# A change to a kernel

A Trainium2 kernel in raw Bass. Each change is traced through the code before it is run; then its result is given, and at the end why.

## The inputs

From the reference program:

~~~python
kernel_name = 'mk_adj_ffn_d2_adj_r2_13e86f'
~~~

The reference program's inputs, by name, type and shape:

~~~text
x: float32 [128, 128, 128]
adj: int32 [128, 128]
L0_gnn_W: float32 [128, 128]
L0_gnn_a: float32 [256, 1]
L0_ffn_gamma: float32 [128]
L0_ffn_beta: float32 [128]
L0_ffn_Wr: float32 [128, 8]
L0_ffn_br: float32 [8]
L0_ffn_W1: float32 [8, 128, 256]
L0_ffn_b1: float32 [8, 256]
L0_ffn_W2: float32 [8, 256, 128]
L0_ffn_b2: float32 [8, 128]
L1_gnn_W: float32 [128, 128]
L1_gnn_a: float32 [256, 1]
L1_ffn_router_w: float32 [32, 128]
L1_ffn_router_b: float32 [32]
L1_ffn_W1: float32 [32, 128, 32]
L1_ffn_b1: float32 [32, 32]
L1_ffn_W2: float32 [32, 32, 128]
L1_ffn_b2: float32 [32, 128]
~~~

## The kernel

This version passes the check below. Parts that the changes do not touch are left out, as marked.

~~~python
from contextlib import ExitStack
import concourse.bass as bass
from concourse import mybir
F32 = mybir.dt.float32
BF16 = mybir.dt.bfloat16
I32 = mybir.dt.int32
U32 = mybir.dt.uint32
ALU = mybir.AluOpType
ACT = mybir.ActivationFunctionType
AX = mybir.AxisListType
P = 128
NGRAPH = 128
G = 4
T = G * P
NG = NGRAPH // G
NTOK = NGRAPH * P
E0, H0 = 8, 256
E1, H1 = 32, 32
EPS = 1e-5
SLOPE = (0.2, 0.01)
# ... lines 21 to 38 stand in the diff
NX, NS, ND = 7, 10, 4
APART = 6
def first_of_two(n):
    return 0 if n % NS < (n - APART) % NS else 1
BATCH = [[(2 * b, 2) for b in range(NG // 2)] for l in range(2)]
ORDER = [(l * NG + g, k) for l in range(2) for g, k in BATCH[l]]
# ... lines 45 to 53 left out
RB = 4 * G
LOGITS = (T - G * E0, T - G * E1)
def program(nc, x, adj, W_0, a_0, gamma, beta, Wr, br, W1_0, b1_0, W2_0, b2_0,
            W_1, a_1, rw, rb, W1_1, b1_1, W2_1, b2_1, out):
    with ExitStack() as ctx:
        def sb(name, shape, dt=F32):
            return ctx.enter_context(nc.sbuf_tensor(name, shape, dt))
        sems = {}
        def sem(name):
            if name not in sems:
                sems[name] = ctx.enter_context(nc.semaphore(name))
            return sems[name]
        def after(eng, name, n, per=1, k=None):
            if n >= 0:
                eng.wait_ge(sem(name), per * n + (per if k is None else k))
        bank = [ctx.enter_context(nc.psum_tensor(f"bank{i}", [P, T], F32)) for i in range(8)]
        TP, XP, HB, SM = bank[0], bank[1], bank[4], bank[7]
        SB, AB = bank[2:4], bank[5:7]
        xs0 = nc.dram_tensor("xs0", [DUMMY[0] + P, ROW], F32, kind="Internal").ap()
        xs1 = nc.dram_tensor("xs1", [DUMMY[1] + P, ROW], F32, kind="Internal").ap()
        xs = (xs0, xs1)
        x2d = nc.dram_tensor("x2d", [NTOK, XW], F32, kind="Internal").ap()
        wpd = nc.dram_tensor("wpd", [NB[0] * P, PW], F32, kind="Internal").ap()
# ... lines 77 to 86 left out
        codes = sb("codes", [P, NB[0]])
# ... lines 88 to 101 left out
        wrc = [sb("wrc0", [P, E0]), sb("wrc1", [P, E1])]
        cl = [sb("cl0", [P, E0]), sb("cl1", [P, E1])]
        brrow = sb("brrow", [P, E0])
        rw_row = sb("rw_row", [E1, P])
        rwT = sb("rwT", [P, E1])
# ... lines 107 to 113 stand in the diff
        iota = sb("iota", [P, E1 + 1])
        tcoli = sb("tcoli", [P, 2], I32)
        tcol = sb("tcol", [P, 2])
        regi = sb("regi", [P, E1 // 2], I32)
        regf = sb("regf", [P, E1 // 2])
        first = [sb(f"first{l}", [P, NB[l] // 2, 2]) for l in range(2)]
# ... lines 120 to 124 left out
        xT = sb("xT", [P, T])
        x1T = sb("x1T", [P, T])
# ... lines 127 to 133 left out
        hg = [sb(f"hg{s}", [P, T]) for s in range(3)]
# ... lines 135 to 139 left out
        pt = sb("pt", [P, T])
# ... lines 141 to 145 left out
        staged = sb("staged", [P, NS, G, ROW + 1])
        stag = [staged[:, s, :, :] for s in range(NS)]
# ... lines 148 to 151 left out
        ma = sb("ma", [P, RB])
        mb = sb("mb", [P, RB])
        k1 = sb("k1", [P, RB])
        k2 = sb("k2", [P, RB])
        sd = sb("sd", [P, RB])
# ... lines 157 to 162 stand in the diff
        posoh = sb("posoh", [P, RB * NB[0]])
        dst = [sb(f"dst{s}", [P, RB], U32) for s in range(ND)]
        cnt = sb("cnt", [P, E1])
        cnti = sb("cnti", [P, E1], I32)
        ntsh = sb("ntsh", [P, E1], I32)
        cum = [sb(f"cum{s}", [P, 2 * E1]) for s in range(2)]
        ge = sb("ge", [P, 2, E1])
        gc = sb("gc", [P, 2, E1])
        bk = sb("bk", [P, 2])
        start = sb("start", [P, 2])
        off = sb("off", [P, 2])
        ohb = sb("ohb", [P, 2, E1])
        rb_ = sb("rb_", [P, E1])
        rbs = sb("rbs", [P, 2])
        sgs = sb("sgs", [P, 2])
        ta = sb("ta", [P, 2])
        tb = sb("tb", [P, 2])
        tc = sb("tc", [P, 2])
# ... lines 181 to 189 stand in the diff
            adj_i = raw("adj_i", [P, P], I32)
            adj_f = raw("adj_f", [P, P])
            arow = raw("arow", [P, 2, 2, P])
            wprod = raw("wprod", [P, 2, 2, P])
# ... lines 194 to 196 left out
            v1raw = raw("v1raw", [P, E1 * H1])
        NXI, NW, NO = 20, 6, 14
        with ExitStack() as first_mixture:
            def fm(name, shape):
                return first_mixture.enter_context(nc.sbuf_tensor(name, shape, F32))
# ... lines 202 to 208 left out
            ob = fm("ob", [P, NO, XW])
            st2 = [fm(f"st2_{s}", [P, 6]) for s in range(2)]
            mv2 = [fm(f"mv2_{s}", [P, 2, 2]) for s in range(2)]
            ve2 = fm("ve2", [P, 2])
# ... lines 213 to 225 stand in the diff
                skip_runtime_bounds_check_because="the table is made from counts of rows")[1]
        def column(engine, l, k, t, top):
            n = min(8, NTILE[l] - t)
            return numbers(engine, tab[l][2 * k + t // P:2 * k + t // P + 1, t % P:t % P + n], top)
# ... lines 230 to 232 left out
        vflat = vt[:, :, :].rearrange("p e c -> p (e c)")
# ... lines 234 to 237 left out
        def _(sp):
            def const(name, dst_, src):
                sp.dma_start(dst_, src).then_inc(sem(name), 16)
            def load(n):
# ... lines 242 to 256 stand in the diff
            for l, a in enumerate((a_0, a_1)):
                const("graph_in", arow[:, l, :, :], a.rearrange("(o k f) u -> o k (f u)", o=1, k=2).broadcast_to([P, 2, P]))
            const("adj_in", adj_i[:, :], adj)
            load(1)
            const("route_in", gcol[:, :], gamma.rearrange("(p u) -> p u", u=1))
            const("route_in", bcol[:, :], beta.rearrange("(p u) -> p u", u=1))
            const("route_in", wr_sb[:, :], Wr)
            const("route_in", brrow[:, :], br.rearrange("(u e) -> u e", u=1).broadcast_to([P, E0]))
            const("route_in", rw_row[:, :], rw)
            const("route_in", cl[1][:, :], rb.rearrange("(u e) -> u e", u=1).broadcast_to([P, E1]))
            const("w1_in", w1raw[:, :].rearrange("p (e h) -> p e h", e=E0), W1_0.rearrange("e d h -> d e h"))
            const("w1_in", b1row[:, :], b1_0.rearrange("e (c p) -> (e c) p", c=2))
            for n in range(2, NX):
                load(n)
            for c in range(2):
                const("w2_in", w2s[:, c * E0 * P:(c + 1) * E0 * P].rearrange("p (e d) -> p e d", e=E0),
                      W2_0[:, c * P:(c + 1) * P, :].rearrange("e p d -> p e d"))
# ... lines 274 to 282 stand in the diff
            pairs = [(a, b) for a in range(E0) for b in range(a + 1, E0)]
            for n in range(NX, NG):
                load(n)
                if n == NX + 1:
                    sp.wait_ge(sem("w1c"), 1)
                    sp.wait_ge(sem("spare"), 4)
                for k in range(max(2 * (n - NX - 1), 0), min(2 * (n - NX - 1) + 2, len(pairs))):
# ... lines 290 to 296 stand in the diff
            for t in range(NTILE[0]):
                if t >= NXI:
                    sp.wait_ge(*rows_out(t - NXI))
                if t % 8 == 0:
                    row = column(mybir.EngineType.SP, 0, 0, t, DUMMY[0])
                    wrow = column(mybir.EngineType.SP, 0, 1, t, (NB[0] - 1) * P)
                sp.dma_start(xi[t % NXI][:, :], xs0[bass.ds(row[t % 8], P), :]).then_inc(sem(f"tile_in{t % NXI}"), 16)
                after(sp, "gelu", t - NW)
                sp.dma_start(wt[t % NW][:, :], wpd[bass.ds(wrow[t % 8], P), :]).then_inc(sem(f"wt_in{t % NW}"), 16)
            for t in range(NTILE[0] - 15, NTILE[0], 2):
# ... lines 307 to 313 stand in the diff
                j, q = divmod(t, 4)
                if q == 0 and j >= NXQ:
                    sp.wait_ge(sem(f"stored{(j - NXQ) % NOQ}"), 16 * G * ((j - NXQ) // NOQ + 1))
                if t % 8 == 0:
                    row = column(mybir.EngineType.SP, 1, 0, t, DUMMY[1])
                sp.dma_start(xq[j % NXQ][:, q, :], xs1[bass.ds(row[t % 8], P), :]).then_inc(sem(f"tile_in{j % NXQ}"), 16)
            for s in range(NOQ):
                uses = sum(1 for j in range(QUADS) if j % NOQ == s)
                sp.wait_ge(sem(f"stored{s}"), 16 * G * uses)
        @block.gpsimd
        def _(pool):
# ... lines 325 to 333 left out
            def spreads(l, i):
# ... lines 335 to 338 left out
                if enters:
                    after(pool, "xn_g", n + 1 - NS)
                if leaves:
                    m = n - 5
                    s = m % NS
                    if m >= NS:
                        pool.wait_ge(sem(f"scattered{s}"), 16 * G * (m // NS))
# ... lines 346 to 349 left out
                pool.tensor_tensor(ve[:, own], v, e, ALU.add).then_inc(sem("var_eps"), 1)
# ... lines 351 to 375 left out
            pool.iota(regi[:, :], pattern=[[REGION, E1 // 2]], base=0, channel_multiplier=0).then_inc(sem("iotas"), 1)
# ... lines 377 to 382 left out
            pool.memset(pad[:, ID:ID + 1].bitcast(I32), NOWHERE).then_inc(sem("pad"), 1)
            pool.memset(vt[:, :, :], 0.0).then_inc(sem("vt_zero"), 1)
# ... lines 385 to 393 left out
            def graph_layer(l):
# ... lines 395 to 400 left out
                for i in range(max(leave) + 1):
                    if (0, 5)[l] <= i < NG + 5:
                        spreads(l, i)
                    if l == 0 and i == 3:
                        pool.wait_ge(sem("b2_in"), 16)
                        pool.tensor_scalar(b2s[:, :], b2raw[:, :], -1.0, None, ALU.add).then_inc(sem("b2_less"), 1)
# ... lines 407 to 417 left out
            for j in range(len(TWOS) + 1):
                if j < len(TWOS):
# ... lines 420 to 422 left out
                    pool.tensor_tensor(ve2[:, 0:k], mv2[j % 2][:, 0:k, 1], eps[:, 0, 0:k], ALU.add).then_inc(sem("x2_ve"), 1)
# ... lines 424 to 431 left out
            for j in range(QUADS):
                after(pool, "oq", j)
                for q in range(4):
                    pool.indirect_dma_start(out=orow, out_offset=bass.IndirectOffsetOnAxis(
                        ap=xq[j % NXQ][:, q, ID:ID + 1].bitcast(U32), axis=0),
                        in_=oq[j % NOQ][:, q, :], in_offset=None, bounds_check=NTOK - 1,
                        oob_is_err=False).then_inc(sem(f"stored{j % NOQ}"), 16)
        @block.vector
        def _(dve):
            links = [0]
            def link(op):
                op.then_inc(sem("link"), 1)
                links[0] += 1
                dve.wait_ge(sem("link"), links[0])
            def settled():
                dve.wait_ge(sem("link"), links[0])
            def mark(op):
                op.then_inc(sem("link"), 1)
                links[0] += 1
                return op
# ... lines 452 to 463 left out
            def spread_parts(i):
# ... lines 465 to 474 left out
                def three():
                    settled()
                    after(dve, "var_eps", i)
                    dve.scalar_tensor_tensor(var[:, own], sm[:, own], 1.0 / P, qm[:, own], ALU.mult, ALU.add).then_inc(sem("moments"), 1)
# ... lines 479 to 485 left out
            dve.tensor_scalar(cmat[:, :], ident[:, :], -1.0 / P, None, ALU.add)
            for l in range(2):
                w = wraw[l][:, 0:P].unsqueeze(1).broadcast_to([P, 2, P])
                link(dve.tensor_tensor(wprod[:, l, :, :], w, arow[:, l, :, :], ALU.mult))
                last = dve.reduce_sum(wraw[l][:, P:P + 2], wprod[:, l, :, :], AX.X)
# ... lines 491 to 493 left out
            dve.tensor_scalar(mask[0][:, :], adj_f[:, :], 0.0, MASKED, ALU.is_le, ALU.mult)
            dve.tensor_scalar(mask[1][:, :], adj_f[:, :], 0.0, MASKED, ALU.is_equal, ALU.mult).then_inc(sem("mask"), 1)
            dve.wait_ge(sem("wcat_ps"), 1)
            for l in range(2):
                o = l * (P + 2)
                dve.tensor_copy(wcat[l][:, :], SM[:, o:o + P])
                dve.tensor_copy(wa1[l][:, :], SM[:, o + P:o + P + 1].broadcast_to([P, P]))
                last = dve.tensor_copy(wa2[l][:, :], SM[:, o + P + 1:o + P + 2].broadcast_to([P, P]))
            last.then_inc(sem("wcat"), 1)
            def routing_weights(part):
                if part == 0:
                    dve.wait_ge(sem("route_in"), 16 * 6)
                    link(dve.tensor_scalar(gk[:, :], gcol[:, :], (1.0 + EPS) ** -0.5, None, ALU.mult))
                    dve.tensor_scalar(wrg[:, :], wr_sb[:, :], gk[:, 0:1], None, ALU.mult).then_inc(sem("gk"), 1)
# ... lines 508 to 510 left out
                else:
                    dve.wait_ge(sem("wrc_ps"), 1)
                    dve.tensor_copy(wrc[0][:, :], SM[:, 0:E0])
                    dve.tensor_copy(wrc[1][:, :], SM[:, E0:E0 + E1])
                    dve.tensor_tensor(cl[0][:, :], SM[:, E0 + E1:E0 + E1 + E0], brrow[:, :], ALU.add).then_inc(sem("wrc"), 1)
# ... lines 516 to 532 stand in the diff
                link(dve.memset(shift[:, :, 1], -(P - 1.0)))
            def expert_weights(part):
                if part == 0:
                    link(dve.memset(bdiag[:, :, :], 0.0))
                    for k in range(E0 * 2):
                        last = dve.tensor_copy(bdiag[:, k, k:k + 1], bcol[:, 0:1])
                    last.then_inc(sem("bdiag"), 1)
                elif part == 3:
                    dve.wait_ge(sem("w1_in"), 16 * 2)
                    dve.tensor_scalar(w1g[:, :], w1raw[:, :], gk[:, 0:1], None, ALU.mult).then_inc(sem("w1g"), 1)
                elif part == 1:
                    dve.wait_ge(sem("b1_ps"), 1)
                    dve.tensor_tensor(b1t[:, :], AB[1][0:E0 * 2, 0:P], b1row[:, :], ALU.add).then_inc(sem("b1t"), 1)
# ... lines 546 to 561 left out
            def residual(n):
                l = n // NG
                after(dve, "er", n)
                if n >= NS:
                    dve.wait_ge(sem(f"scattered{n % NS}"), 16 * G * (n // NS))
                to = stag[n % NS][:, :, 0:P]
                if l == 0:
                    link(dve.scalar_tensor_tensor(qq[:, :, :], ee[:, :, :], 1.0, xb[n % NX][:, :, 0:P], ALU.min, ALU.add))
                    dve.tensor_tensor(to, qq[:, :, :], rl[:, :, :], ALU.add).then_inc(sem("x1"), 1)
                else:
                    dve.tensor_tensor(to, xb[n % NX][:, :, 0:P], rl[:, :, :], ALU.add).then_inc(sem("x1"), 1)
            def scores(n):
# ... lines 574 to 577 left out
                dve.scalar_tensor_tensor(nm[:, :], nmax[:, :], SLOPE[l], nmax[:, :], ALU.mult, ALU.min).then_inc(sem("nm"), 1)
            def ge3(t, k, E):
                return t[:, 0:k * G * E].rearrange("p (g e) -> p g e", e=E)
            def logits(n):
# ... lines 582 to 586 left out
                dve.tensor_tensor(ge3(lgb, k, E)[:, o:o + G, :], SM[:, LOGITS[n // NG]:LOGITS[n // NG] + G * E].rearrange("p (g e) -> p g e", g=G),
                                  stag[n % NS][:, :, RS:RS + 1].broadcast_to([P, G, E]), ALU.mult).then_inc(sem("lg"), 1)
            def wide(c, k, E):
                return c[:, 0:k * G].unsqueeze(2).broadcast_to([P, k * G, E])
            def rows(t, k, E):
                return t[:, 0:E].unsqueeze(1).broadcast_to([P, k * G, E])
            def best(src, k, E, r, m, key):
                a, c = ge3(la, k, E), ge3(lk, k, E)
                link(dve.reduce_max(m[:, 0:k * G], src, AX.X))
                link(dve.tensor_tensor(a, src, wide(m, k, E), ALU.is_ge))
                link(dve.tensor_tensor(c, a, rows(r, k, E), ALU.mult))
                link(dve.reduce_max(key[:, 0:k * G], c, AX.X))
            def first0(b, k):
                E = E0
                L = ge3(lg, k, E)
                link(dve.tensor_tensor(L, ge3(lgb, k, E), rows(cl[0], k, E), ALU.add))
                best(L, k, E, powers, ma, k1)
            def second0(b, k):
                E = E0
                L = ge3(lg, k, E)
                link(dve.tensor_tensor(ge3(la, k, E), rows(powers, k, E), wide(k1, k, E), ALU.is_equal))
                link(dve.scalar_tensor_tensor(L, ge3(la, k, E), -1e38, L, ALU.mult, ALU.add))
                best(L, k, E, powers, mb, k2)
            def pair0(b, k):
                w = k * G
                mark(dve.tensor_tensor(ka[:, 0:w], k1[:, 0:w], k2[:, 0:w], ALU.add))
                dve.tensor_tensor(sd[:, 0:w], k1[:, 0:w], k2[:, 0:w], ALU.is_gt)
                after(dve, "th", b - 1)
                mark(dve.tensor_tensor(hd[:, 0:w], ma[:, 0:w], mb[:, 0:w], ALU.subtract))
                settled()
                dve.scalar_tensor_tensor(hd[:, 0:w], sd[:, 0:w], 0.5, hd[:, 0:w], ALU.subtract, ALU.mult).then_inc(sem("hd"), 1)
                after(dve, "rank_ps", b - 1)
                dve.tensor_tensor(ge3(oh, k, NB[0]), rows(codes, k, NB[0]), wide(ka, k, NB[0]), ALU.is_equal).then_inc(sem("oh"), 1)
            def route1(b, k):
                E = E1
                link(dve.tensor_tensor(ge3(lg, k, E), ge3(lgb, k, E), rows(cl[1], k, E), ALU.add))
# ... lines 623 to 628 stand in the diff
                B = NB[l]
                after(dve, "rank_ps", b)
                r = SM[:, 0:(w + 1) * B].rearrange("p (g e) -> p g e", e=B)
                old, new = base[b % 2], base[(b + 1) % 2]
                dve.tensor_tensor(new[:, 0:B], old[:, 0:B], r[:, w, :], ALU.add).then_inc(sem("base"), 1)
                dve.tensor_tensor(ge3(pos, k, B), r[:, 0:w, :], old[:, 0:B].unsqueeze(1).broadcast_to([P, w, B]),
                                  ALU.add).then_inc(sem("ranks_read"), 1)
                if l == 0:
                    after(dve, "th", b)
                    h = 0
                    while h < k:
                        s = (g + h) % NS
                        run = min(k - h, NS - s)
                        t = th[:, h * G:(h + run) * G].rearrange("p (r g) -> p r g", g=G)
# ... lines 643 to 648 stand in the diff
                    for m in range(ORDER[b - ND][0], sum(ORDER[b - ND])):
                        dve.wait_ge(sem(f"scattered{m % NS}"), 16 * G * (m // NS + 1))
                with nc.allow_low_precision(reason="row numbers are whole and below 2**24"):
                    dve.reduce_sum(dst[b % ND][:, 0:w], ge3(posoh, k, B), AX.X,
                                   apply_absolute_value=True).then_inc(sem("dst"), 1)
                after(dve, "base", b)
            def tile_table(l):
                B = NB[l]
                end = base[len(BATCH[0]) % 2 if l == 0 else len(ORDER) % 2][:, 0:B]
# ... lines 658 to 667 stand in the diff
                link(dve.tensor_copy(cum[0][:, E1:E1 + B], ntsh[:, 0:B]))
                for k in range(5):
                    a, d = cum[k % 2], cum[(k + 1) % 2]
                    link(dve.tensor_tensor(d[:, E1:E1 + B], a[:, E1:E1 + B], a[:, E1 - 2 ** k:E1 - 2 ** k + B], ALU.add))
                c = cum[1][:, E1:E1 + B].unsqueeze(1).broadcast_to([P, 2, B])
                link(dve.tensor_tensor(ge[:, :, 0:B], tcol[:, :].unsqueeze(2).broadcast_to([P, 2, B]), c, ALU.is_ge))
# ... lines 674 to 690 stand in the diff
                last = dve.tensor_scalar(tabf[l][:, 1, :], bk[:, :], float((P, VW)[l]), None, ALU.mult)
                if l == 0:
                    link(dve.tensor_scalar(ta[:, :], bk[:, :], 7.0, None, ALU.is_ge))
                    for thr in (13.0, 18.0, 22.0, 25.0, 27.0):
                        link(dve.scalar_tensor_tensor(ta[:, :], bk[:, :], thr, ta[:, :], ALU.is_ge, ALU.add))
                    dve.tensor_scalar(tabf[0][:, 2, :], ta[:, :], float(P), None, ALU.mult)
                    link(dve.tensor_scalar(tb[:, :], ta[:, :], -0.5, 7.5, ALU.mult, ALU.add))
                    link(dve.tensor_tensor(tb[:, :], tb[:, :], ta[:, :], ALU.mult))
                    link(dve.tensor_tensor(tc[:, :], bk[:, :], tb[:, :], ALU.subtract))
                    link(dve.scalar_tensor_tensor(td[:, :], tc[:, :], 1.0, ta[:, :], ALU.add, ALU.add))
                    last = dve.tensor_scalar(tabf[0][:, 3, :], td[:, :], float(P), None, ALU.mult)
# ... lines 702 to 704 left out
                dve.tensor_copy(tab[l][0:n, :], SM[0:n, 0:P]).then_inc(sem("table"), 1)
            def graph_layer(l):
                at = 0 if l == 0 else len(BATCH[0])
                for i in range(NG + 8):
# ... lines 709 to 732 left out
                    if i == 4:
                        dve.tensor_copy(base[at % 2][:, 0:NB[l]],
                                        first[l][:, :, :].rearrange("p a b -> p (a b)")).then_inc(sem("base0"), 1)
# ... lines 736 to 766 left out
            def scaled(t):
                dve.wait_ge(sem(f"tile_in{t % NXI}"), 16 * (t // NXI + 1))
                after(dve, "xn_ps", t - 2)
                dve.tensor_scalar(xn[t % 2][:, :], xi[t % NXI][:, 0:P], xi[t % NXI][:, RS:RS + 1], None,
                                  ALU.mult).then_inc(sem("xn"), 1)
            experts = [[], []]
            def biased(t, h):
# ... lines 774 to 778 left out
                dve.scalar_tensor_tensor(to, b2s[:, bass.ds(experts[h][t % 8], P)], x[:, (WLO, WHI)[h]:(WLO, WHI)[h] + 1],
                                         x[:, 0:P] if h == 0 else to, ALU.mult, ALU.add).then_inc(sem("biased"), 1)
            scaled(0)
            dve.wait_ge(sem("b2_less"), 1)
            for i in range(NTILE[0] + 5):
# ... lines 784 to 797 left out
                if 0 <= t < NTILE[0]:
# ... lines 799 to 802 left out
                    dve.scalar_tensor_tensor(ya[t % 2][:, :], YB[t % 2][:, 0:P], xi[s][:, WLO:WLO + 1], xr[t % 3][:, :],
                                             ALU.mult, ALU.add).then_inc(sem("ya"), 1)
                if 0 <= i - 3 < NTILE[0]:
                    biased(i - 3, 0)
                if 0 <= t < NTILE[0]:
                    after(dve, "ya", t)
                    dve.scalar_tensor_tensor(ob[:, t % NO, 0:P], YB[t % 2][:, P:2 * P], xi[s][:, WHI:WHI + 1], ya[t % 2][:, :],
                                             ALU.mult, ALU.add).then_inc(sem("l2_read"), 1)
                if 0 <= i - 3 < NTILE[0]:
# ... lines 812 to 820 left out
            for i in range(QUADS + 2):
                j = i
                if j < QUADS:
                    dve.wait_ge(sem(f"tile_in{j % NXQ}"), 16 * (len(range(j % NXQ, NTILE[0], NXI)) + 4 * (j // NXQ + 1)))
                    after(dve, "xq_ps", j - 1)
                    dve.tensor_tensor(xnq[:, :, :], xq[j % NXQ][:, :, 0:P],
# ... lines 827 to 836 stand in the diff
            act.wait_ge(sem("ident"), 1)
            act.activation(identb[:, :], ident[:, :], ACT.Copy).then_inc(sem("identb"), 1)
            def spare(k):
                after(act, "spare_ps", k)
                if k < 4:
# ... lines 842 to 849 stand in the diff
                    n = l * NG + i
                    if 0 <= i - 1 < NG:
                        after(act, "tx_ps", n - 1)
                        after(act, "s_ps", n - 2)
                        act.activation(xT[:, :], TP[:, :], ACT.Copy).then_inc(sem("xT"), 1)
# ... lines 855 to 858 left out
                    if 0 <= i - 2 < NG:
# ... lines 860 to 863 left out
                        for q in range(G):
                            act.activation(p1[:, q, :], S[:, q, :], ACT.Exp, bias=nm[:, q:q + 1])
                            last = act.activation(p2[:, q, :], S[:, q, :], ACT.Exp, bias=nm[:, q:q + 1], scale=SLOPE[l])
# ... lines 867 to 869 left out
                    if 0 <= i - 4 < NG:
# ... lines 871 to 874 left out
                        for q in range(G):
# ... lines 876 to 878 left out
                            last = act.activation(rl[:, q, :], z, ACT.Relu, scale=rinv[m % 3][:, q:q + 1])
                        last.then_inc(sem("er"), 1)
                    if 0 <= i - 5 < NG:
                        after(act, "x1_ps", n - 5)
                        after(act, "lg_ps", n - 6)
                        act.activation(x1T[:, :], XP[:, :], ACT.Copy).then_inc(sem("x1T"), 1)
                    if i < NG:
# ... lines 886 to 889 left out
                        for q in range(G):
                            inverse = stag[n % NS][:, q, RA:RA + 1] if l == 0 else xb[n % NX][:, q, P:XW]
                            last = act.activation(xs_[:, q, :], xb[n % NX][:, q, 0:P], ACT.Copy, scale=inverse)
                        last.then_inc(sem("xn_g"), 1)
                    if 0 <= i - 1 < NG:
# ... lines 895 to 897 left out
                        act.activation(hg[m % 3][:, :], HB[:, :], ACT.Copy).then_inc(sem("hg"), 1)
                    if 0 <= i - 2 < NG:
                        after(act, "pt_ps", n - 2)
                        after(act, "att_ps", n - 3)
# ... lines 902 to 908 stand in the diff
            for t in range(NTILE[0]):
                after(act, "l1", t)
                after(act, "l2", t - 2)
                for j in range(4):
                    c = (j // 2) * EW + H0 + j % 2
                    last = act.activation(hT[t % 2][:, j, :], HID[t % 2][:, j, :], ACT.Gelu, bias=wt[t % NW][:, c:c + 1])
                last.then_inc(sem("gelu"), 1)
# ... lines 916 to 937 stand in the diff
            for i in range(QUADS + 1):
                if 2 <= i + 1 < QUADS:
                    copies(i + 1)
                if i < QUADS:
                    after(act, "xq_ps", i)
                    after(act, "hq_ps", i - 1)
                    act.activation(xnqT[:, :], TQ[:, :], ACT.Copy).then_inc(sem("xnqT"), 1)
# ... lines 945 to 949 left out
        def _(pe):
            pe.wait_ge(sem("wraw"), 1)
            for l in range(2):
                last = pe.matmul(SM[:, l * (P + 2):(l + 1) * (P + 2)], cmat[:, :], wraw[l][:, :], start=(l == 0), stop=(l == 1),
                                 skip_group_check=True)
            last.then_inc(sem("wcat_ps"), 1)
            pe.wait_ge(sem("identb"), 1)
            def routing_weights(part):
# ... lines 958 to 963 left out
                pe.matmul(SM[:, 0:E0], cmat[:, :], wrg[:, :], start=True, stop=False, skip_group_check=True)
                pe.matmul(SM[:, E0:E0 + E1], cmat[:, :], rwT[:, :], start=False, stop=False, skip_group_check=True)
                pe.matmul(SM[:, E0 + E1:E0 + E1 + E0], bcol[:, 0:1].broadcast_to([P, P]), wr_sb[:, :], start=False, stop=True,
                          skip_group_check=True).then_inc(sem("wrc_ps"), 1)
# ... lines 968 to 978 left out
            def spare(k):
                if k < 4:
                    pe.wait_ge(sem("w1g"), 1)
                    pe.matmul(TP[:, :], cmat[:, :], w1g[:, k * T:(k + 1) * T], start=True, stop=True).then_inc(sem("spare_ps"), 1)
# ... lines 983 to 990 left out
            def graph_layer(l):
                E = (E0, E1)[l]
                B = NB[l]
                for i in range(NG + 8):
                    n = l * NG + i
                    if 0 <= i - 1 < NG:
# ... lines 997 to 1002 left out
                        for q in range(G):
                            c = slice(q * P, (q + 1) * P)
                            last = pe.matmul(HB[:, c], xT[:, c], wcat[l][:, :], start=(q == 0), stop=(q == G - 1),
                                             skip_group_check=True)
# ... lines 1007 to 1016 left out
                        pe.matmul(S[:, :], wa2[l][:, :], xT[:, :], start=False, stop=True,
                                  skip_group_check=True).then_inc(sem("s_ps"), 1)
                    if 0 <= i - 3 < NG:
# ... lines 1020 to 1025 left out
                        for q in range(G):
                            c = slice(q * P, (q + 1) * P)
                            last = pe.matmul(AB[m % 2][:, c], pt[:, c], hg[m % 3][:, c], start=(q == 0), stop=(q == G - 1),
                                             skip_group_check=True)
# ... lines 1030 to 1076 left out
            pe.wait_ge(sem("table"), 1)
            pe.wait_ge(sem("w2_in"), 16 * 2)
            for i in range(NTILE[0] + 3):
                if i < NTILE[0]:
# ... lines 1081 to 1084 left out
                if 0 <= i - 1 < NTILE[0]:
# ... lines 1086 to 1089 left out
                    for j in range(4):
                        c = (j // 2) * EW + (j % 2) * P
                        last = pe.matmul(HID[t % 2][:, j, :], wt[t % NW][:, c:c + P], xnT[t % 2][:, :], start=(j == 0),
                                         stop=(j == 3), skip_group_check=True)
                    last.then_inc(sem("l1"), 1)
                if i >= 3:
                    t = i - 3
                    expert = [numbers(mybir.EngineType.PE, tab[0][2 * h + 4 + t // P:2 * h + 5 + t // P, t % P:t % P + 1], (E0 - 1) * P)[0]
# ... lines 1098 to 1100 left out
                    for h in range(2):
                        e = expert[h]
                        to = YB[t % 2][:, h * P:(h + 1) * P]
                        for c in range(2):
                            last = pe.matmul(to, hT[t % 2][:, 2 * h + c, :], w2s[:, bass.ds(e + c * E0 * P, P)],
# ... lines 1106 to 1113 stand in the diff
                    after(pe, "xnq", j)
                    after(pe, "xnqT", j - 1)
# ... lines 1116 to 1129 stand in the diff
                    after(pe, "vq", j)
# ... lines 1131 to 1137 stand in the diff
        "L0_ffn_b1", "L0_ffn_W2", "L0_ffn_b2", "L1_gnn_W", "L1_gnn_a", "L1_ffn_router_w", "L1_ffn_router_b",
        "L1_ffn_W1", "L1_ffn_b1", "L1_ffn_W2", "L1_ffn_b2"]
def kernel(**inputs):
    import numpy as np
    import concourse.bacc as bacc
# ... lines 1143 to 1153 left out
~~~

## The check

Each version is built for the chip and then run in the instruction-level simulator with its race detector on. The run must end, and the outputs must be finite and agree with the reference within bounds. A version can fail by a data race, a semaphore race, a deadlock, NaN or inf, wrong values, a read of memory that it has not written, or a refusal by the build. The simulator fills memory that was never written with NaN and refuses most reads of bytes that still belong to an earlier tile.

## Change 1, to the kernel above

~~~diff
--- before.py
+++ after.py
@@ -21,18 +21,22 @@
 MASKED = -(2.0 ** 100)
 REGION = NTOK + 2 * P
 NB = (E0 * (E0 - 1) // 2, E1)
-NTILE = (NTOK // P + NB[0] - 1, NTOK // P + NB[1])
+NU = (NB[0], E1 // 2)
+NTILE = ((NTOK - NU[0]) // P + NU[0], ((NTOK - NU[1]) // P + NU[1] + 3) // 4 * 4)
+NFILL = (NB[0], E1 // 2)
+SPFILL = (16, 9)
 QUADS = NTILE[1] // 4
 SECOND = {i: i - 2 for i in range(3, QUADS + 2)}
 SECOND[1] = 0
-DUMMY = (NB[0] // 2 * REGION, NB[1] // 2 * REGION)
+DUMMY = (NB[0] // 2 * REGION, NTOK + NB[1] // 2 * REGION)
 ROW = 132
 WLO, WHI, RS, ID = 128, 129, 130, 131
 RA = ROW
 NOWHERE = 1 << 20
 EW = H0 + 2
 PW = 2 * EW
-VW = H1 + 1 + P
+HW = 64 + H1 + 1
+VW = HW + 1 + P
 XW = P + 1
 TWOS = [(t, 2) for t in range(0, NTILE[0] - 1, 2)] + [(t, 1) for t in range(NTILE[0] // 2 * 2, NTILE[0])]
 OF_TILE = [(j, t - a) for j, (a, k) in enumerate(TWOS) for t in range(a, a + k)]
@@ -107,7 +111,7 @@
         w1c = sb("w1c", [P, E0, EW])
         w2s = sb("w2s", [P, E0 * H0])
         b2s = sb("b2s", [P, E0 * P])
-        vt = sb("vt", [P, E1, VW])
+        vt = sb("vt", [P, E1 // 2, VW])
         revi = sb("revi", [P, E1], I32)
         rev = sb("rev", [P, E1])
         iotai = sb("iotai", [P, E1 + 1], I32)
@@ -157,6 +161,8 @@
         hd = sb("hd", [P, RB])
         th = sb("th", [P, RB])
         ka = sb("ka", [P, RB])
+        oddi = sb("oddi", [P, RB], I32)
+        odd = sb("odd", [P, RB])
         oh = sb("oh", [P, RB * NB[0]], BF16)
         base = [sb(f"base{s}", [P, E1]) for s in range(2)]
         pos = sb("pos", [P, RB * NB[0]])
@@ -181,9 +187,10 @@
         td = sb("td", [P, 2])
         fillf = sb("fillf", [P, E1])
         filli = [sb(f"filli{l}", [P, E1], I32) for l in range(2)]
+        cntu = sb("cntu", [P, NU[1]])
         tabf = [sb(f"tabf{l}", [P, 4, 2]) for l in range(2)]
         tab = [sb(f"tab{l}", [8, P], I32) for l in range(2)]
-        hqT = [sb(f"hqT{s}", [H1 + 1, T]) for s in range(2)]
+        hqT = [sb(f"hqT{s}", [HW, T]) for s in range(2)]
         with ExitStack() as early:
             def raw(name, shape, dt=F32):
                 return early.enter_context(nc.sbuf_tensor(name, shape, dt))
@@ -213,13 +220,15 @@
         TX = [bank[0][:, 0:P], bank[1][:, 0:P]]
         HID = [bank[2][:, :].rearrange("p (j s) -> p j s", j=4), bank[3][:, :].rearrange("p (j s) -> p j s", j=4)]
         YB = [bank[4][:, 0:2 * P], bank[5][:, 0:2 * P]]
-        NXQ, NOQ, NVQ = 12, 8, 5
+        NXQ, NOQ, NVQ = 10, 5, 4
         xq = [sb(f"xq{s}", [P, G, ROW]) for s in range(NXQ)]
         xnq = sb("xnq", [P, G, P])
         xnqT = sb("xnqT", [P, T])
-        vq = [sb(f"vq{s}", [P, G, H1 + 1]) for s in range(NVQ)]
+        vq = [sb(f"vq{s}", [P, G, VW]) for s in range(NVQ)]
+        ta_q = sb("ta_q", [P, G, P])
+        tb_q = sb("tb_q", [P, G, P])
         oq = [sb(f"oq{s}", [P, G, P]) for s in range(NOQ)]
-        TQ, HQ, YQ = bank[0], bank[1:3], bank[3:5]
+        TQ, HQ, YQ = bank[0], bank[1:3], (bank[3:5], bank[5:7])
         def numbers(engine, ap, top):
             return nc.values_load_multi_w_load_instructions(
                 ap, engines=[engine], min_val=0, max_val=top,
@@ -242,15 +251,15 @@
                 l, g = divmod(n, NG)
                 after(sp, "x1", n - NX)
                 sp.dma_start(xb[n % NX][:, :, 0:(P, XW)[l]], xg[l][g]).then_inc(sem(f"x_in{n % NX}"), 16)
-            def fills(l, half):
+            def fills(l):
                 sp.wait_ge(sem("fill_row"), l + 1)
-                for r in numbers(mybir.EngineType.SP, filli[l][0:1, 16 * half:min(16 * half + 16, NB[l])], DUMMY[l] - P):
+                for r in numbers(mybir.EngineType.SP, filli[l][0:1, 0:SPFILL[l]], DUMMY[l] - P):
                     sp.dma_start(xs[l][bass.ds(r, P), :], pad[:, :]).then_inc(sem(f"filled{l}"), 16)
             def scattered(l):
                 for s in range(NS):
                     uses = sum(1 for n in range((l + 1) * NG) if n % NS == s)
                     sp.wait_ge(sem(f"scattered{s}"), 16 * G * uses)
-                sp.wait_ge(sem(f"filled{l}"), 16 * (NB[l] + 1))
+                sp.wait_ge(sem(f"filled{l}"), 16 * (NFILL[l] + 1))
             load(0)
             const("graph_in", wraw[0][:, 0:P], W_0)
             const("graph_in", wraw[1][:, 0:P], W_1)
@@ -274,9 +283,11 @@
             const("b2_in", b2raw[:, :], b2_0.rearrange("(u e) d -> u (e d)", u=1).broadcast_to([P, E0 * P]))
             const("v_in", v1raw[:, :].rearrange("p (e h) -> p e h", e=E1), W1_1.rearrange("e d h -> d e h"))
             sp.wait_ge(sem("vt_zero"), 1)
-            const("v2_in", vt[0:H1, :, H1 + 1:VW], W2_1.rearrange("e h d -> h e d"))
-            const("v2_in", vt[H1:H1 + 1, :, H1 + 1:VW], b2_1.rearrange("(u e) d -> u e d", u=1))
-            sp.dma_start(vt[0:H1, :, H1], b1_1.rearrange("e h -> h e"), allow_slow_non_contiguous=True).then_inc(sem("v2_in"), 16)
+            for h in range(2):
+                const("v2_in", vt[64 * h:64 * h + H1, :, HW + 1:VW], W2_1.rearrange("(k b) h d -> b h k d", b=2)[h])
+                const("v2_in", vt[64 * h + H1:64 * h + H1 + 1, :, HW + 1:VW], b2_1.rearrange("(u k b) d -> b u k d", u=1, b=2)[h])
+                sp.dma_start(vt[64 * h:64 * h + H1, :, HW], b1_1.rearrange("(k b) h -> b h k", b=2)[h],
+                             allow_slow_non_contiguous=True).then_inc(sem("v2_in"), 16)
             sp.wait_ge(sem("pad"), 2)
             for l in range(2):
                 sp.dma_start(xs[l][DUMMY[l]:DUMMY[l] + P, :], pad[:, :]).then_inc(sem(f"filled{l}"), 16)
@@ -290,7 +301,7 @@
                     for h in range(2):
                         sp.dma_start(wpd[k * P:(k + 1) * P, h * EW:(h + 1) * EW],
                                      w1c[:, pairs[k][h], :]).then_inc(sem("wpd"), 16)
-            fills(0, 0)
+            fills(0)
             scattered(0)
             sp.wait_ge(sem("wpd"), 16 * 2 * len(pairs))
             sp.wait_ge(sem("table"), 1)
@@ -307,7 +318,7 @@
                 sp.wait_ge(*rows_out(t))
             for n in range(NG, 2 * NG):
                 load(n)
-            fills(1, 0)
+            fills(1)
             scattered(1)
             sp.wait_ge(sem("table"), 2)
             for t in range(NTILE[1]):
@@ -516,17 +527,19 @@
             def tables(part):
                 if part == 1:
                     return numbers_ready()
-                for s in range(2):
-                    dve.memset(hqT[s][H1:H1 + 1, :], 1.0)
+                dve.wait_ge(sem("vt_zero"), 1)
+                dve.memset(vt[H1:H1 + 1, :, HW], 1.0)
+                dve.memset(vt[64 + H1:HW, :, HW], 1.0).then_inc(sem("vt_one"), 1)
             def numbers_ready():
                 dve.wait_ge(sem("iotas"), 1)
                 dve.tensor_copy(rev[:, :], revi[:, :])
                 dve.tensor_copy(iota[:, :], iotai[:, :])
                 dve.tensor_copy(tcol[:, :], tcoli[:, :])
                 link(dve.tensor_copy(regf[:, :], regi[:, :]))
-                for l in range(2):
-                    dve.tensor_copy(first[l][:, :, 0], regf[:, 0:NB[l] // 2])
-                    dve.tensor_scalar(first[l][:, :, 1], regf[:, 0:NB[l] // 2], -1.0, -(REGION - 1.0), ALU.mult, ALU.add)
+                dve.tensor_copy(first[0][:, :, 0], regf[:, 0:NB[0] // 2])
+                dve.tensor_scalar(first[0][:, :, 1], regf[:, 0:NB[0] // 2], -1.0, -(REGION - 1.0), ALU.mult, ALU.add)
+                dve.tensor_scalar(first[1][:, :, 0], regf[:, :], -1.0, -(NTOK - 1.0), ALU.mult, ALU.add)
+                dve.tensor_scalar(first[1][:, :, 1], regf[:, :], float(NTOK), None, ALU.add)
                 dve.memset(sgn[:, :, 0], 1.0)
                 dve.memset(sgn[:, :, 1], -1.0)
                 dve.memset(shift[:, :, 0], 0.0)
@@ -623,6 +636,9 @@
                 best(ge3(lg, k, E), k, E, rev, ma, k1)
                 after(dve, "rank_ps", b - 1)
                 dve.tensor_tensor(ge3(oh, k, E), rows(rev, k, E), wide(k1, k, E), ALU.is_equal).then_inc(sem("oh"), 1)
+                link(dve.tensor_copy(oddi[:, 0:k * G], k1[:, 0:k * G]))
+                link(dve.tensor_scalar(oddi[:, 0:k * G], oddi[:, 0:k * G], 1, None, ALU.bitwise_and))
+                mark(dve.tensor_copy(odd[:, 0:k * G], oddi[:, 0:k * G]))
             def places(b):
                 g, k = ORDER[b]
                 l, w = g // NG, k * G
@@ -643,6 +659,16 @@
                         dve.tensor_scalar(staged[:, s:s + run, :, WLO], t, 0.5, 0.5, ALU.mult, ALU.add)
                         dve.tensor_scalar(staged[:, s:s + run, :, WHI], t, -0.5, 0.5, ALU.mult, ALU.add)
                         h += run
+                else:
+                    settled()
+                    h = 0
+                    while h < k:
+                        s = (g + h) % NS
+                        run = min(k - h, NS - s)
+                        t = odd[:, h * G:(h + run) * G].rearrange("p (r g) -> p r g", g=G)
+                        dve.tensor_scalar(staged[:, s:s + run, :, WLO], t, -1.0, 1.0, ALU.mult, ALU.add)
+                        dve.tensor_copy(staged[:, s:s + run, :, WHI], t)
+                        h += run
                 after(dve, "ranks_read", b)
                 link(dve.tensor_tensor(ge3(posoh, k, B), ge3(pos, k, B), ge3(oh, k, B), ALU.mult))
                 if b >= ND:
@@ -658,10 +684,20 @@
                 f = first[l][:, :, :].rearrange("p a b -> p (a b)")
                 s = sgn[:, :, :].rearrange("p a b -> p (a b)")[:, 0:B]
                 sh = shift[:, :, :].rearrange("p a b -> p (a b)")[:, 0:B]
-                link(dve.tensor_tensor(fillf[:, 0:B], end, s, ALU.mult))
-                dve.tensor_tensor(filli[l][:, 0:B], fillf[:, 0:B], sh, ALU.add).then_inc(sem("fill_row"), 1)
-                link(dve.tensor_tensor(cnt[:, 0:B], end, f, ALU.subtract))
-                link(dve.tensor_scalar(cnti[:, 0:B], cnt[:, 0:B], P - 1.0, None, ALU.add))
+                U = NU[l]
+                if l == 0:
+                    link(dve.tensor_tensor(fillf[:, 0:B], end, s, ALU.mult))
+                    dve.tensor_tensor(filli[l][:, 0:B], fillf[:, 0:B], sh, ALU.add).then_inc(sem("fill_row"), 1)
+                    link(dve.tensor_tensor(cnt[:, 0:B], end, f, ALU.subtract))
+                    link(dve.tensor_scalar(cnti[:, 0:B], cnt[:, 0:B], P - 1.0, None, ALU.add))
+                else:
+                    ends = end.rearrange("p (k b) -> p k b", b=2)
+                    dve.tensor_copy(filli[l][:, 0:U], ends[:, :, 1]).then_inc(sem("fill_row"), 1)
+                    link(dve.tensor_tensor(cnt[:, 0:B], end, f, ALU.subtract))
+                    counts = cnt[:, 0:B].rearrange("p (k b) -> p k b", b=2)
+                    link(dve.tensor_tensor(cntu[:, 0:U], counts[:, :, 0], counts[:, :, 1], ALU.add))
+                    link(dve.tensor_scalar(cnti[:, 0:U], cntu[:, 0:U], P - 1.0, None, ALU.add))
+                B = U
                 for c in range(2):
                     dve.memset(cum[c][:, 0:E1], 0.0)
                 link(dve.tensor_scalar(ntsh[:, 0:B], cnti[:, 0:B], 7, None, ALU.logical_shift_right))
@@ -674,17 +710,25 @@
                 link(dve.tensor_tensor(gc[:, :, 0:B], ge[:, :, 0:B], c, ALU.mult))
                 dve.reduce_sum(bk[:, :], ge[:, :, 0:B], AX.X)
                 link(dve.reduce_max(start[:, :], gc[:, :, 0:B], AX.X))
-                link(dve.tensor_tensor(rb_[:, 0:B], f, s, ALU.mult))
-                link(dve.tensor_tensor(rb_[:, 0:B], rb_[:, 0:B], sh, ALU.add))
+                if l == 0:
+                    link(dve.tensor_tensor(rb_[:, 0:B], f, s, ALU.mult))
+                    link(dve.tensor_tensor(rb_[:, 0:B], rb_[:, 0:B], sh, ALU.add))
+                else:
+                    link(dve.tensor_scalar(rb_[:, 0:U], ends[:, :, 0], -1.0, 1.0, ALU.mult, ALU.add))
                 dve.tensor_tensor(off[:, :], tcol[:, :], start[:, :], ALU.subtract)
                 link(dve.tensor_tensor(ohb[:, :, 0:B], iota[:, 0:B].unsqueeze(1).broadcast_to([P, 2, B]),
                                        bk[:, :].unsqueeze(2).broadcast_to([P, 2, B]), ALU.is_equal))
-                dve.tensor_tensor(ge[:, :, 0:B], ohb[:, :, 0:B], rb_[:, 0:B].unsqueeze(1).broadcast_to([P, 2, B]), ALU.mult)
-                link(dve.tensor_tensor(gc[:, :, 0:B], ohb[:, :, 0:B], s.unsqueeze(1).broadcast_to([P, 2, B]), ALU.mult))
-                dve.reduce_sum(rbs[:, :], ge[:, :, 0:B], AX.X)
-                link(dve.reduce_sum(sgs[:, :], gc[:, :, 0:B], AX.X))
-                link(dve.tensor_tensor(ta[:, :], off[:, :], sgs[:, :], ALU.mult))
-                link(dve.scalar_tensor_tensor(tb[:, :], ta[:, :], float(P), rbs[:, :], ALU.mult, ALU.add))
+                op = dve.tensor_tensor(ge[:, :, 0:B], ohb[:, :, 0:B], rb_[:, 0:B].unsqueeze(1).broadcast_to([P, 2, B]), ALU.mult)
+                if l == 0:
+                    link(dve.tensor_tensor(gc[:, :, 0:B], ohb[:, :, 0:B], s.unsqueeze(1).broadcast_to([P, 2, B]), ALU.mult))
+                    dve.reduce_sum(rbs[:, :], ge[:, :, 0:B], AX.X)
+                    link(dve.reduce_sum(sgs[:, :], gc[:, :, 0:B], AX.X))
+                    link(dve.tensor_tensor(ta[:, :], off[:, :], sgs[:, :], ALU.mult))
+                    link(dve.scalar_tensor_tensor(tb[:, :], ta[:, :], float(P), rbs[:, :], ALU.mult, ALU.add))
+                else:
+                    link(op)
+                    link(dve.reduce_sum(rbs[:, :], ge[:, :, 0:B], AX.X))
+                    link(dve.scalar_tensor_tensor(tb[:, :], off[:, :], float(P), rbs[:, :], ALU.mult, ALU.add))
                 link(dve.tensor_scalar(ta[:, :], bk[:, :], float(B), float(DUMMY[l]), ALU.is_equal, ALU.mult))
                 dve.tensor_tensor(tabf[l][:, 0, :], ta[:, :], tb[:, :], ALU.add)
                 link(dve.tensor_scalar(bk[:, :], bk[:, :], B - 1.0, None, ALU.min))
@@ -827,10 +871,20 @@
                                       xq[j % NXQ][:, :, RS:RS + 1].broadcast_to([P, G, P]), ALU.mult).then_inc(sem("xnq"), 1)
                 j = SECOND.get(i, -1)
                 if j >= 0:
+                    ya_q, yb_q = (Y[j % 2][:, :].rearrange("p (g f) -> p g f", g=G) for Y in YQ)
+                    row = xq[j % NXQ]
                     after(dve, "yq", j)
+                    for q in range(G):
+                        dve.tensor_scalar(ta_q[:, q, :], ya_q[:, q, :], row[:, q, WLO:WLO + 1], None, ALU.mult).then_inc(sem("ta_q"), 1)
+                    for q in range(G):
+                        after(dve, "ta_q", G * j + q)
+                        op = dve.scalar_tensor_tensor(tb_q[:, q, :], yb_q[:, q, :], row[:, q, WHI:WHI + 1], ta_q[:, q, :],
+                                                      ALU.mult, ALU.add)
+                    op.then_inc(sem("tb_q"), 1)
                     if j >= NOQ:
                         dve.wait_ge(sem(f"stored{j % NOQ}"), 16 * 4 * (j // NOQ))
-                    dve.scalar_tensor_tensor(oq[j % NOQ][:, :, :], YQ[j % 2][:, :].rearrange("p (g f) -> p g f", g=G), 0.0, xq[j % NXQ][:, :, 0:P], ALU.max,
+                    after(dve, "tb_q", j)
+                    dve.scalar_tensor_tensor(oq[j % NOQ][:, :, :], tb_q[:, :, :], 0.0, row[:, :, 0:P], ALU.max,
                                              ALU.add).then_inc(sem("oq"), 1)
         @block.scalar
         def _(act):
@@ -842,8 +896,9 @@
                     act.activation(w1c[:, 2 * k:2 * k + 2, 0:H0], TP[:, :].rearrange("p (e h) -> p e h", e=2),
                                    ACT.Copy).then_inc(sem("spare"), 1)
                 else:
-                    act.wait_ge(sem("v2_in"), 16 * 3)
-                    act.activation(vt[:, (k - 4) * 16:(k - 3) * 16, 0:H1], TP[:, :].rearrange("p (e h) -> p e h", e=16),
+                    act.wait_ge(sem("v2_in"), 16 * 6)
+                    act.activation(vt[:, (k - 4) * 8:(k - 3) * 8, 0:P].rearrange("p k (b h) -> p k b h", b=2)[:, :, :, 0:H1],
+                                   TP[:, :].rearrange("p (k b h) -> p k b h", k=8, b=2),
                                    ACT.Copy).then_inc(sem("spare"), 1)
             def graph_layer(l):
                 for i in range(NG + 8):
@@ -902,7 +957,7 @@
                         act.activation(pt[:, :], XP[:, :], ACT.Copy).then_inc(sem("pt"), 1)
             def fills(l):
                 act.wait_ge(sem("fill_row"), l + 1)
-                for r in numbers(mybir.EngineType.Activation, filli[l][0:1, 16:NB[l]], DUMMY[l] - P):
+                for r in numbers(mybir.EngineType.Activation, filli[l][0:1, SPFILL[l]:NFILL[l]], DUMMY[l] - P):
                     act.dma_start(xs[l][bass.ds(r, P), :], pad[:, :]).then_inc(sem(f"filled{l}"), 16)
             graph_layer(0)
             fills(0)
@@ -916,22 +971,22 @@
             graph_layer(1)
             fills(1)
             act.wait_ge(sem("table"), 2)
-            act.wait_ge(sem("v2_in"), 16 * 3)
+            act.wait_ge(sem("v2_in"), 16 * 6)
             def copies(j):
                 if j % 2 == 0:
-                    expert[:] = column(mybir.EngineType.Activation, 1, 1, 4 * j, (E1 - 1) * VW)
-                after(act, "hq_ps", j - NVQ)
-                after(act, "hqT", j - NVQ)
+                    expert[:] = column(mybir.EngineType.Activation, 1, 1, 4 * j, (E1 // 2 - 1) * VW)
+                after(act, "yq", j - NVQ)
                 for q in range(4):
-                    last = act.activation(vq[j % NVQ][:, q, :], vflat[:, bass.ds(expert[4 * (j % 2) + q], H1 + 1)], ACT.Copy)
+                    last = act.activation(vq[j % NVQ][:, q, :], vflat[:, bass.ds(expert[4 * (j % 2) + q], VW)], ACT.Copy)
                 last.then_inc(sem("vq"), 1)
             def inner(j):
                 after(act, "hq_ps", j)
                 after(act, "yq", j - 2)
                 for q in range(4):
                     c = slice(q * P, (q + 1) * P)
-                    last = act.activation(hqT[j % 2][0:H1, c], HQ[j % 2][0:H1, c], ACT.Relu, bias=vq[j % NVQ][0:H1, q, H1:H1 + 1])
+                    last = act.activation(hqT[j % 2][:, c], HQ[j % 2][0:HW, c], ACT.Relu, bias=vq[j % NVQ][0:HW, q, HW:HW + 1])
                 last.then_inc(sem("hqT"), 1)
+            act.wait_ge(sem("vt_one"), 1)
             expert = []
             copies(0)
             copies(1)
@@ -1106,8 +1161,6 @@
                                              start=(h == 0 and c == 0), stop=(h == 1 and c == 1), skip_group_check=True)
                     last.then_inc(sem("l2"), 1)
             graph_layer(1)
-            pe.wait_ge(sem("table"), 2)
-            pe.wait_ge(sem("v2_in"), 16 * 3)
             for i in range(QUADS + 2):
                 j = i
                 if j < QUADS:
@@ -1116,14 +1169,14 @@
                     turn(TQ, xnq, "xq_ps")
                 j = SECOND.get(i, -1)
                 if j >= 0:
-                    if j % 2 == 0:
-                        expert = column(mybir.EngineType.PE, 1, 1, 4 * j, (E1 - 1) * VW)
                     after(pe, "hqT", j)
                     after(pe, "oq", j - 2)
-                    for q in range(4):
-                        last = pe.matmul(YQ[j % 2][:, q * P:(q + 1) * P], hqT[j % 2][0:H1 + 1, q * P:(q + 1) * P],
-                                         vflat[0:H1 + 1, bass.ds(expert[4 * (j % 2) + q] + (H1 + 1), P)], start=(q == 0), stop=(q == 3),
-                                         skip_group_check=True)
+                    for h in range(2):
+                        rows_ = slice(64 * h, 64 * h + H1 + 1)
+                        for q in range(4):
+                            last = pe.matmul(YQ[h][j % 2][:, q * P:(q + 1) * P], hqT[j % 2][rows_, q * P:(q + 1) * P],
+                                             vq[j % NVQ][rows_, q, HW + 1:VW], start=(q == 0), stop=(q == 3),
+                                             skip_group_check=True)
                     last.then_inc(sem("yq"), 1)
                 j = i
                 if j < QUADS:
@@ -1131,7 +1184,7 @@
                     after(pe, "xnqT", j)
                     after(pe, "hqT", j - 2)
                     for q in range(4):
-                        last = pe.matmul(HQ[j % 2][0:H1, q * P:(q + 1) * P], vq[j % NVQ][:, q, 0:H1],
+                        last = pe.matmul(HQ[j % 2][0:HW, q * P:(q + 1) * P], vq[j % NVQ][:, q, 0:HW],
                                          xnqT[:, q * P:(q + 1) * P], start=(q == 0), stop=(q == 3), skip_group_check=True)
                     last.then_inc(sem("hq_ps"), 1)
 _INS = ["x", "adj", "L0_gnn_W", "L0_gnn_a", "L0_ffn_gamma", "L0_ffn_beta", "L0_ffn_Wr", "L0_ffn_br", "L0_ffn_W1",
~~~

### Trace

**Step 1. Hunks in order.**
- Constants: `NU`=(28,16), new `NTILE`, `NFILL`, `SPFILL`, `DUMMY[1]`, `HW`=97, `VW`=226.
- `vt` becomes [P,16,226]; new `oddi`, `odd`, `cntu`; `hqT` becomes [97,T].
- `NXQ`,`NOQ`,`NVQ` = 10,5,4; `vq` holds full rows; new `ta_q`,`tb_q`; `YQ` becomes banks 3:5 and 5:7.
- SP: `fills(l)`, `filled{l}` totals, six `v2_in` DMAs.
- DVE `tables`: ones into `vt`, semaphore `vt_one`; new `first[1]`.
- DVE `route1`/`places`: `odd` into `staged` columns WLO and WHI.
- DVE `tile_table`: pair counts, row bases, no signs for layer 1.
- DVE second mixture: `ta_q`, `tb_q`, `oq`.
- ACT: `spare`, `fills`, `copies`, `inner`. PE: waits removed, two row halves in `yq`, wider `hq_ps`.

**Step 2. Constants.** `NTILE[0]` = 16356//128 + 28 = 155, as before. `NTILE[1]` = 16368//128 + 16 = 143, rounded up to 144; `QUADS` = 36. Sixteen units with 16384 rows need at most 143 tiles, so 144 suffices. REGION = 16640, so `DUMMY[1]` = 16384 + 266240 = 282624, and `xs1` has 282624 + 128 rows. All are below 2**24.

**Step 3. Regions.** Even experts start at -(16640k + 16383) and count up, so absolute rows descend from kR+16383. Odd experts ascend from kR+16384. A pair occupies [kR+16384-c0, kR+16384+c1), contiguous. The odd end plus 128 fill rows meets the next pair's low end only if c1+128+c0' > 16640; c1+c0' is at most 16384, so that cannot happen. The last fill also ends before 282624.

**Step 4. Fills.** Layer 0: SP 16, ACT 12, one dummy, total 29 = `NFILL`+1. Layer 1: SP 9, ACT 7, one dummy, total 17. `filli[1]` takes `ends[:, :, 1]`, the row after the odd part. Counts agree.

**Step 5. Space.** In the second mixture `vq` goes from 2640 to 14464 bytes (+11824), `ta_q`/`tb_q` add 4096, `xq` drops 4224 and `oq` drops 6144: +5552. `vt` drops from 20608 to 14464, -6144. The small additions are 192 bytes (`hqT` keeps its 2048 bytes per partition per copy). Net about -400.

**Step 6. `vt` contents.** Zeros first; SP and DVE both wait `vt_zero`. The DMAs fill rows 0:32 and 64:96 in column 97 and rows 0:33 and 64:97 in columns 98:226. DVE writes 1.0 at rows 32 and 96 of column 97, disjoint from the DMAs. ACT writes columns 0:32 and 64:96. Columns 32 and 96 stay zero, so `hqT` rows 32 and 96 are relu(0+1)=1, which multiply the b2 rows. ACT waits `v2_in` 96 and `vt_one` before the copies. Sound.

**Step 7. Could PE need the removed waits?** PE now reads weights only from `vq`: `after(pe, "vq", j)` for the first product, and `hqT` for the second, which follows `hq_ps`. PE no longer reads `tab` or `vt` here. Closed.

**Step 8. Row tiles.** Lhs and rhs start at 0 or 64 with 33 rows each. The Trainium skill says different row tiles must not write one PSUM bank at the same time; h=0 uses banks 3,4 and h=1 uses 5,6. Reuse after two quads waits `oq` j-2. For j=0 banks 3 and 5, for j=1 banks 4 and 6, for j=2 banks 3 and 5 after `oq` 0.

**Step 9. `vq` slots.** `copies(4)` waits `yq` 0, at ACT trip 3. PE issues `yq` 0 at trip 1, from `hqT` 0; that `inner` call stands in left-out lines, though its own waits need only `hq_ps` 0. No cycle is visible.

**Step 10. DVE second part.** `ta_q` increments once per q; the wait for index 4j+q asks 4j+q+1, met by that very op. `tb_q` increments on the last of four and `oq` waits it. `oq` slot 5 waits `stored0` at 64. `row` in `xq` is not reloaded until `stored` of quad j. Each instruction has one PSUM tensor. Ordered.

**Step 11. `odd`.** `route1` links the copy and the AND, marks the last copy, and `places` calls `settled()`. `dst` is signalled later on the same DVE queue. Parity of `k1` equals that of the expert if `rev` is 32-e; the filling of `revi` is left out, so this stays open without weight.

**Step 12. `tile_table` up to `bk`.** With B=16, five doublings end in `cum[1]`. `bk` counts units whose cumulative tile count is at most t; `start` is the largest such count. For t inside a unit, `rb_` = 1 - end0 = kR+16384-c0, matching step 3, and `tb` = off*128 + rbs is right.

**Step 13. What of tiles past the last used one?** There `bk`=16 and `start` = the total number of tiles, U. `ohb` compares iota 0..15 with 16, so it is all zero and `rbs`=0. Before, `ta` = off*sgs with sgs=0, so `tb`=0 and the row was exactly DUMMY. Now the line is `dve.scalar_tensor_tensor(tb[:, :], off[:, :], float(P), rbs[:, :], ALU.mult, ALU.add)`, with no factor that vanishes. So `tb` = 128*(t-U), and `tabf[l][:, 0, :]` = 282624 + 128*(t-U).

**Step 14. Do such tiles run?** SP loops t over all 144. U is the sum of 16 ceilings; with average half-tile padding U is near 136. For U=136: t=136 gives 282624, legal; t=137 gives 282752, the first row past `xs1`; t=143 gives 283520, reading up to row 283648. Only U of 143 avoids it, since t=143 would then have off 0. That needs padding of almost a whole tile in every unit, which drawn inputs will not give.

**Step 15. Does anything clamp it?** `numbers(..., DUMMY[1])` states a maximum of 282624, but `skip_runtime_bounds_check_because` drops the check. The three left-out lines before `tab` is copied are not shown; the printed sum is the final arithmetic on row 0. `sp.dma_start(xq[j % NXQ][:, q, :], xs1[bass.ds(row[t % 8], P), :])` then leaves the tensor.

**Step 16. Weighing.** Layouts, semaphores, banks and space close. Trailing layer-1 tiles get rows beyond `xs1` on every schedule. The forecast is an out-of-bounds DRAM access in the second mixture. A milder course exists if the simulator lets it read neighbouring DRAM: the ID column would then be arbitrary bits, mostly dropped by `bounds_check` in the store, or NaN in idle rows.

Verdict before the run: it reads memory that it has not written, or goes out of bounds (chance of passing: 14 in 100).

### Result

The version read memory that it had not written, or went out of bounds.

~~~text
OOBError: RegAP byte_offset=149293056 out of bounds for memref xs1 with byte size max_offset=149293056
~~~

## Trying a fix

Step 13 found this: both numbers in the message are 282752 * 132 * 4 = 149293056, the first byte past `xs1`, so a trailing tile got `DUMMY[1]` + 128. The repair must make `off` vanish where `bk` equals 16, as `sgs` did before.

~~~diff
--- before.py
+++ after.py
@@ -728,4 +728,5 @@
                 else:
                     link(op)
+                    link(dve.scalar_tensor_tensor(off[:, :], bk[:, :], B - 1.0, off[:, :], ALU.is_le, ALU.mult))
                     link(dve.reduce_sum(rbs[:, :], ge[:, :, 0:B], AX.X))
                     link(dve.scalar_tensor_tensor(tb[:, :], off[:, :], float(P), rbs[:, :], ALU.mult, ALU.add))
~~~

For `bk` up to 15 the factor is 1 and `off` keeps its value; for 16 it is 0, so `tb` is 0 and every idle tile reads the dummy rows at 282624. `bk` is clamped only later, and `link` orders both the read and the rewrite of `off`. No count or space changes. The remaining risk is a fault hidden in the last quads or in the compared values, such as the parity resting on `revi`. Chance of passing: 81 in 100.

The patched version passed the check.

The pass confirms that with `off` zeroed where `bk` is 16 no row leaves `xs1`, and that no hidden fault shows on the drawn inputs; the patched version was not run on a chip. The patch cures the fault at its source. It adds one small linked DVE instruction to the layer-1 branch of `tile_table` and gives up no part of the change. Layer 0 keeps its `sgs` factor and needs no mending.

## Why change 1 failed

The deciding rule, which the message states for the simulator, is that an access stays inside its tensor. Before the change, and still in layer 0, `off` was multiplied by `sgs`, which is zero when no unit matches. That factor was the only protection: `numbers` skips the runtime bounds check, so no printed line stops such a row before the load. What a chip would do with that address is not shown.

The trace in hindsight. The forecast was right, and by the right cause: step 13 found the lost zero factor, and step 14 names the row at which the load stops.

Step 10, "`oq` slot 5 waits `stored0`": there are five slots, 0 to 4; quad 5 uses slot 0, and the value 64 is right. Step 10, "Each instruction has one PSUM tensor": the `oq` instruction reads `tb_q` and `xq`, so it has none.

Step 14's U near 136 was an estimate; the failure shows that U was below 143 but not its value. Steps 9, 11 and 15 leaned on left-out lines; the message settles step 15, since nothing clamped the row. The patched version leaves the layouts and waits closed in the other steps unchanged, and it passed in the simulator. Whether a stray ID read past `xs1` would have been stored into a real row was not run.

To carry over. When a factor is removed from an address calculation, evaluate the new formula for the padding entries too, where the one-hot selects nothing, and compare the largest start row, plus the number of rows that one access covers, with the tensor's row count.
